# A change to a kernel

A Trainium2 kernel in raw Bass. Each change is traced through the code before it is run; then its result is given, and at the end why.

## The inputs

The reference program's inputs, by name, type and shape:

~~~text
L0_attn_x: float32 [8, 512, 256]
L0_attn_W_attn: float32 [256, 768]
L0_attn_b_attn: float32 [768]
L0_attn_W_proj: float32 [256, 256]
L0_attn_b_proj: float32 [256]
L0_attn_bias_table: float32 [32, 16]
L0_ffn_Wg: float32 [8, 256]
L0_ffn_W1: float32 [8, 512, 256]
L0_ffn_b1: float32 [8, 512]
L0_ffn_A1: float32 [8, 16, 256]
L0_ffn_B1: float32 [8, 512, 16]
L0_ffn_W2: float32 [8, 256, 512]
L0_ffn_b2: float32 [8, 256]
L0_ffn_A2: float32 [8, 16, 512]
L0_ffn_B2: float32 [8, 256, 16]
L0_ffn_W3: float32 [8, 512, 256]
L0_ffn_b3: float32 [8, 512]
L0_ffn_A3: float32 [8, 16, 256]
L0_ffn_B3: float32 [8, 512, 16]
L0_c: float32 [8, 256]
L0_wmod: float32 [256, 1536]
~~~

## The kernel

This version passes the check below. Parts that the changes do not touch are left out, as marked.

~~~python
from contextlib import ExitStack
import numpy as np
import concourse.bass as bass
from concourse import mybir
F32 = mybir.dt.float32
F32R = mybir.dt.float32r
I32 = mybir.dt.int32
U32 = mybir.dt.uint32
ALU = mybir.AluOpType
ACT = mybir.ActivationFunctionType
AX = mybir.AxisListType
P = 128
B, T, C = 8, 512, 256
H = 16
D = C // H
E, R, HID = 8, 16, 512
TT = T // P
KC = C // P
HK = HID // P
HH = H // 2
# ... lines 21 to 24 left out
FT = 256
REGION = B * T + 2 * FT
# ... lines 27 to 30 left out
P_AT = {3: 0, 2: 512, 1: 896, 0: 1152}
TR_AT = {0: (0, 0), 1: (1, 0), 3: (1, 384), 2: (2, 0)}
PT_AT = {0: 0, 1: 512, 3: 896, 2: 1024}
TR_SLOT = [(0, 512), (512, 512), (1024, 256)]
NPROB = 1280
STEPS = H
AUX_PRO = ["hT0", "hT1", "q", "k"]
# ... lines 38 to 55 left out
    before = step_tasks(kind, i, [AUX_MID]) if place else step_tasks(kind, i - 1, [AUX_END])
# ... lines 57 to 60 left out
    pro, first, loop, last = len(AUX_PRO), len(tasks("first")), len(tasks("loop")), len(tasks("last"))
# ... lines 62 to 100 left out
def setup(nc, sem, w_attn, b_qk, b_v, w_proj, b_proj, bias_table, onehot, wg, cT, wmod, mod_d, k):
    with ExitStack() as ctx:
        def sb(name, shape, dt=F32):
            return ctx.enter_context(nc.sbuf_tensor(name, shape, dt))
# ... lines 105 to 108 left out
        bv_col = sb("bv_col", [P, KC])
        wm_rows = sb("wm_rows", [P, KC, 4, C])
        sign = sb("sign", [B, 2, C])
# ... lines 112 to 117 stand in the diff
        mod_ps = ctx.enter_context(nc.psum_tensor("mod_ps", [P, 512], F32))
        row_ps = ctx.enter_context(nc.psum_tensor("row_ps", [P, 2, 512], F32))
# ... lines 120 to 127 stand in the diff
        def _(sp):
            sp.dma_start(table[0:NBUCKET, :], bias_table).then_inc(loaded, 16)
            sp.dma_start(oh_line[:], onehot).then_inc(loaded, 16)
# ... lines 131 to 133 left out
            sp.dma_start(k.bqk[:], b_qk.rearrange("(m p) -> p m", p=P), allow_slow_non_contiguous=True).then_inc(loaded, 16)
            sp.dma_start(bv_col[:], b_v.rearrange("(m p) -> p m", p=P), allow_slow_non_contiguous=True).then_inc(loaded, 16)
# ... lines 136 to 146 left out
        def _(pe):
# ... lines 148 to 153 left out
            for part in range(2):
                for m in range(KC):
                    col = (part * KC + m) * B
                    for kc in range(KC):
                        mm = pe.matmul(mod_ps[:, col:col + B], wmod_cols[:, kc, part * C + m * P:part * C + (m + 1) * P],
                                       k.sc[:, kc, :], start=(kc == 0), stop=(kc == KC - 1))
            mm.then_inc(mod_made, 1)
            for n in range(2):
                for kc in range(KC):
                    mm = pe.matmul(row_ps[0:B, n, :], k.sc[:, kc, :], wm_rows[:, kc, 2 * n:2 * n + 2, :].rearrange("p a n -> p (a n)"),
                                   start=(kc == 0), stop=(kc == KC - 1))
            mm.then_inc(rows_made, 1)
            for kc in range(KC):
                mm = pe.matmul(bv_ps[0:1, 0:C], bv_col[:, kc:kc + 1], k.wp[:, kc, :], start=(kc == 0), stop=(kc == KC - 1))
            mm.then_inc(bv_made, 1)
        @block.scalar
        def _(act):
# ... lines 171 to 173 left out
            nc.scalar.mul(k.bqk[:, 0:KC], k.bqk[:, 0:KC], D ** -0.5).then_inc(scaled, 1)
# ... lines 175 to 178 left out
        def _(dve):
            v = nc.vector
            v.memset(table[NBUCKET:NBUCKET + 1, :], MASKED).then_inc(masked, 1)
# ... lines 182 to 188 stand in the diff
            dve.wait_ge(mod_made, 1)
            v.tensor_copy(k.mod_c[:, 0, :, :], mod_ps[:, 0:KC * B].rearrange("p (k b) -> p k b", k=KC))
            v.tensor_scalar(k.mod_c[:, 1, :, :], mod_ps[:, KC * B:2 * KC * B].rearrange("p (k b) -> p k b", k=KC),
                            1.0, None, ALU.add)
            dve.wait_ge(bv_made, 1)
            v.tensor_tensor(k.bp_row[:], k.bp_row[:], bv_ps[0:1, 0:C], ALU.add).then_inc(bp_step, 1)
            v.memset(k.bp_parts[:].bitcast(F32), 0.0).then_inc(bp_step, 1)
# ... lines 196 to 209 left out
            v.tensor_tensor(mod_g, sign[:], mod_g, ALU.mult).then_inc(g_signed, 1)
            dve.wait_ge(g_signed, 1)
            v.scalar_tensor_tensor(out=mod_g, in0=mod_g, scalar=0.25, in1=sign[:], op0=ALU.max, op1=ALU.mult
                                   ).then_inc(rows_step, 1)
        @block.gpsimd
        def _(pool):
            g = nc.gpsimd
# ... lines 217 to 222 stand in the diff
            g.affine_select(k.before[:], k.ones[:], [[1, P]], ALU.is_gt, 0.0, base=0, channel_multiplier=-1)
class Kept:
    pass
def attention(nc, sem, x, line_d, qk_d, x1_d, rows_d, mod_d, k):
    with ExitStack() as ctx:
        def sb(name, shape, dt=F32):
            return ctx.enter_context(nc.sbuf_tensor(name, shape, dt))
# ... lines 230 to 249 left out
        rows = sb("rows", [P, TT, C + 2])
        h2 = rows[:, :, 0:C]
        x1 = sb("x1", [P, TT, C])
# ... lines 253 to 267 left out
        slot_b = sb("slot_b", [P, 2 * TT], I32)
        s_bank = [ctx.enter_context(nc.psum_tensor(f"s_bank{i}", [P, 512], F32)) for i in range(4)]
        t_bank = [ctx.enter_context(nc.psum_tensor(f"t_bank{i}", [P, 512], F32)) for i in range(2)]
# ... lines 271 to 277 stand in the diff
        aux_ready, aux_free, hi_done = (sem(n) for n in ("aux_ready", "aux_free", "hi_done"))
        stored = [sem(f"stored{i}") for i in range(2)]
        stacked = [sem(f"stacked{i}") for i in range(2)]
        stats_done, mv_done, var_done, rstd_done, normed = (
            [sem(f"{n}{i}") for i in range(2)] for n in ("stats_done", "mv_done", "var_done", "rstd_done", "normed"))
        mod_b_set, x1_done, h2_scaled, h2_done, rows_named, rows_free = (
            sem(n) for n in ("mod_b_set", "x1_done", "h2_scaled", "h2_done", "rows_named", "rows_free"))
# ... lines 285 to 292 left out
        def _(sp):
            def load_x(b):
                sp.dma_start(xin[:], x[b].rearrange("(t p) c -> p t c", p=P)).then_inc(x_in, 16)
            def stack(kind, b, name):
                i, m = (0 if name[0] == "q" else 1), (1 if name[1:] else 0)
                sp.wait_ge(aux_free, turn_of(kind, b, name) + 1)
                d = qk_d[i][m]
                n = nth_part(kind, b, name)
                sp.dma_start(d[0], part_hi[i][:].bitcast(F32)).then_inc(stored[i], 16)
                sp.dma_start(d[1], part_lo[i][:].bitcast(F32)).then_inc(stored[i], 16)
                sp.wait_ge(stored[i], 32 * n)
                for hh in range(2):
                    for blk in range(4):
                        part = blk % 2 if i == 0 else blk // 2
                        rows = slice(64 * hh + D * blk, 64 * hh + D * (blk + 1))
                        src = d[part].rearrange("(r a d) t -> a d r t", a=2, d=D)[hh]
                        dst = (q_st[m][rows, hh:HH:2, :] if i == 0 else k_st[m][rows, :, :]).bitcast(F32)
                        sp.dma_start(dst, src).then_inc(stacked[i], 16)
# ... lines 311 to 318 left out
            def load_bias(g):
# ... lines 320 to 323 left out
                sp.dma_start(k.bias_w[:, heads, :], skewed[:, :, 0:T]).then_inc(bias_in, 16)
            sp.sem_inc(x1_kept, 16)
            load_x(0)
            load_bias(0)
            sp.wait_ge(cleared, 4)
            stack("pro", 0, "q")
# ... lines 330 to 335 stand in the diff
                    load_x(b + 1)
                for i in range(STEPS):
                    if i == 2 and kind != "first":
# ... lines 339 to 347 left out
        def _(pe):
            def task(kind, b, name):
                turn = turn_of(kind, b, name)
# ... lines 351 to 354 left out
                if name[:2] == "hT":
                    kc = int(name[-1])
                    pe.wait_ge(normed[0], bb + 1)
                    for tt in range(TT):
                        mm = pe.transpose(aux[:, tt * P:(tt + 1) * P], xin[:, tt, kc * P:(kc + 1) * P], k.ident[:])
                elif name in ("q", "q1", "k", "k1"):
                    col = (C if name[0] == "k" else 0) + m * P
                    for kc in range(KC):
                        mm = pe.matmul(aux[:, :], k.wa[:, kc, col:col + P], h_t[:, kc, :], start=(kc == 0), stop=(kc == KC - 1))
# ... lines 364 to 697 left out
        def _(pool):
            g = nc.gpsimd
            def normalise(i, n, src, dst):
# ... lines 701 to 708 left out
                for tt in range(TT):
                    ins = g.tensor_scalar(dst[:, tt, :], src[:, tt, :], mv[i][:, tt, 0:1], rstd[i][:, tt:tt + 1],
# ... lines 711 to 714 left out
            def after(kind, b):
# ... lines 716 to 728 left out
                pool.wait_ge(slot_done, p + 1)
                pool.wait_ge(g2_done, p + 1)
                pool.nop(nofuse=True)
# ... lines 732 to 737 stand in the diff
                    g.indirect_dma_start(rows_d, bass.IndirectOffsetOnAxis(ap=slot_b[:, n:n + 1].bitcast(U32), axis=0),
                                         rows[:, n % TT, :], None).then_inc(scattered, 16)
                pool.wait_ge(kept, p + 1)
                pool.wait_ge(scattered, 16 * 2 * TT * (p + 1))
                pool.sem_inc(rows_free, 1)
            pool.sem_inc(rows_free, 1)
# ... lines 744 to 746 left out
            def body(kind, b):
                if kind in ("first", "loop"):
                    pool.wait_ge(aux_free, start_turn(kind, b))
                    pool.nop(nofuse=True)
                    set_mod_b(b + 1)
                    normalise(0, b + 2, xin, xin)
# ... lines 753 to 759 stand in the diff
        raw = [sb(f"raw{i}", [P, 6, HID]) for i in range(2)]
# ... lines 761 to 767 stand in the diff
        second = sb("second", [P, 2])
        names = sb("names", [P, 2, 2])
        goal = sb("goal", [P, 2], I32)
        x_hi = sb("x_hi", [P, KC, FT], F32R)
        x_lo = sb("x_lo", [P, KC, FT], F32R)
        silu = sb("silu", [P, HK, FT])
        g_full = sb("g_full", [P, HK, FT])
# ... lines 775 to 782 stand in the diff
        n_tiles = sb("n_tiles", [P, E], I32)
# ... lines 784 to 800 stand in the diff
            for e in range(E):
                n.append(eng.value_load(n_tiles[0:1, e:e + 1], min_val=1, max_val=B * T // FT))
                base.append(eng.snap(base[-1] + n[-1]))
            return n, base
        block = ctx.enter_context(nc.Block())
# ... lines 806 to 836 stand in the diff
                sp.wait_ge(turned, g + 1)
# ... lines 838 to 950 stand in the diff
            dve.sem_inc(y_read, 1)
# ... lines 952 to 962 stand in the diff
                                ALU.subtract).then_inc(x_split, 1)
# ... lines 964 to 1056 stand in the diff
                act.wait_ge(res_done, b + 1)
# ... lines 1058 to 1068 stand in the diff
            keep(B - 1)
            for i in range(2):
                act.wait_ge(res_kept[i], 16 * (B // 2))
        @block.vector
        def _(dve):
            v = nc.vector
            for b in range(B):
# ... lines 1076 to 1095 stand in the diff
        def sem(name):
            return ctx.enter_context(nc.semaphore(name))
        def sb(inner, name, shape, dt=F32):
            return inner.enter_context(nc.sbuf_tensor(name, shape, dt))
        line_d = dram("line_d", [H, P, LIN + 1])
# ... lines 1101 to 1112 stand in the diff
            k.iota_e = sb(inner, "iota_e", [P, TT, E])
            k.region = sb(inner, "region", [P, TT, E])
            k.neghalf = sb(inner, "neghalf", [P, TT])
# ... lines 1116 to 1118 left out
            k.wg_sb = sb(inner, "wg_sb", [P, KC, E])
            k.bqk = sb(inner, "bqk", [P, 2 * KC])
            k.bp_parts = sb(inner, "bp_parts", [P, C], F32R)
# ... lines 1122 to 1135 stand in the diff
    from concourse import bacc
# ... lines 1137 to 1150 stand in the diff
            for name, a in arrays.items()}
    out = nc.dram_tensor("out_x", [B, T, C], F32, kind="ExternalOutput").ap()
    build(nc, out=out, **args)
    result = run_bass_kernel_spmd(nc, [arrays], core_ids=[0])
    return result.results[0]["out_x"]
~~~

## The check

Each version is built for the chip and then run in the instruction-level simulator with its race detector on. The run must end, and the outputs must be finite and agree with the reference within bounds. A version can fail by a data race, a semaphore race, a deadlock, NaN or inf, wrong values, a read of memory that it has not written, or a refusal by the build. The simulator fills memory that was never written with NaN and refuses most reads of bytes that still belong to an earlier tile.

## Change 1, to the kernel above

~~~diff
--- before.py
+++ after.py
@@ -112,6 +112,7 @@
         mod_rows = sb("mod_rows", [B, 4, C])
         mod_g = mod_rows[:, 0:4:3, :]
         token_i = sb("token_i", [P, TT], I32)
+        pad_i = sb("pad_i", [P, 2, 2], I32)
         iota_i = sb("iota_i", [P, TT, E], I32)
         region_i = sb("region_i", [P, TT, E], I32)
         line_ps = ctx.enter_context(nc.psum_tensor("line_ps", [P, 2, 512], F32))
@@ -120,8 +121,8 @@
         bv_ps = ctx.enter_context(nc.psum_tensor("bv_ps", [P, 512], F32))
         loaded, masked, silu_done, line_made, rows_made, rows_step, rows_kept = (
             sem(n) for n in ("loaded", "masked", "silu_done", "line_made", "rows_made", "rows_step", "rows_kept"))
-        mod_made, bv_made, scaled, ones_set, iotas, bp_step, g_signed = (
-            sem(n) for n in ("mod_made", "bv_made", "scaled", "ones_set", "iotas", "bp_step", "g_signed"))
+        mod_made, bv_made, scaled, ones_set, iotas, bp_step, g_signed, pad_cleared = (
+            sem(n) for n in ("mod_made", "bv_made", "scaled", "ones_set", "iotas", "bp_step", "g_signed", "pad_cleared"))
         block = ctx.enter_context(nc.Block())
         NLOAD = 10 + 4 * KC
         @block.sync
@@ -182,7 +183,11 @@
             v.memset(k.carry[:], 0.0)
             v.memset(k.neghalf[:], -0.5)
             v.memset(k.to_next[:], float(T))
-            dve.wait_ge(iotas, 3)
+            dve.wait_ge(iotas, 4)
+            for n, pad in enumerate((k.padding, k.preset)):
+                v.memset(pad[:], 0.0).then_inc(pad_cleared, 1)
+                dve.wait_ge(pad_cleared, n + 1)
+                v.tensor_copy(pad[:, :, C], pad_i[:, n, :])
             v.tensor_copy(k.token[:], token_i[:])
             v.tensor_copy(k.iota_e[:], iota_i[:])
             v.tensor_copy(k.region[:], region_i[:])
@@ -217,6 +222,7 @@
             g.iota(iota_i[:], [[0, TT], [1, E]], base=0, channel_multiplier=0).then_inc(iotas, 1)
             g.iota(region_i[:], [[0, TT], [REGION, E]], base=0, channel_multiplier=0).then_inc(iotas, 1)
             g.iota(token_i[:], [[P, TT]], base=-T, channel_multiplier=1).then_inc(iotas, 1)
+            g.iota(pad_i[:], [[FT, 2], [P, 2]], base=2 * B * T, channel_multiplier=1).then_inc(iotas, 1)
             g.memset(k.ones[:], 1.0).then_inc(ones_set, 1)
             pool.wait_ge(ones_set, 1)
             g.affine_select(k.ident[:], k.ones[:], [[1, P]], ALU.is_equal, 0.0, base=0, channel_multiplier=-1)
@@ -271,7 +277,8 @@
         y_bank = ctx.enter_context(nc.psum_tensor("y_bank", [P, 512], F32))
         aux = ctx.enter_context(nc.psum_tensor("aux", [P, 512], F32))
         cleared = sem("cleared")
-        x_in, xr_in, x1_kept, scattered, bias_in = (sem(n) for n in ("x_in", "xr_in", "x1_kept", "scattered", "bias_in"))
+        x_in, xr_in, x1_kept, scattered, bias_in, preset_in = (
+            sem(n) for n in ("x_in", "xr_in", "x1_kept", "scattered", "bias_in", "preset_in"))
         lines_out = [sem(f"lines_out{i}") for i in range(4)]
         scored, biased, exped, transposed = (sem(n) for n in ("scored", "biased", "exped", "transposed"))
         pt_dve, pt_act, pv_done, y_copied, y_recip = (sem(n) for n in ("pt_dve", "pt_act", "pv_done", "y_copied", "y_recip"))
@@ -330,6 +337,9 @@
             stack("pro", 0, "k")
             for g in range(1, 4):
                 load_bias(g)
+            for e in range(E):
+                sp.dma_start(rows_d[e * REGION + FT:e * REGION + 2 * FT, :].rearrange("(u p) c -> p u c", p=P), k.preset[:]
+                             ).then_inc(preset_in, 16)
             def body(kind, b):
                 if kind in ("first", "loop"):
                     sp.wait_ge(aux_free, start_turn(kind, b))
@@ -732,6 +742,7 @@
                 g.tensor_copy(rows[:, :, C + 1], idxf[:, 0, :]).then_inc(rows_named, 1)
                 g.tensor_copy(k.gates_all[:, bass.ds(p, 1), :], gates[:].rearrange("p n t -> p (n t)").unsqueeze(1)
                               ).then_inc(kept, 1)
+                pool.wait_ge(preset_in, 16 * E)
                 pool.wait_ge(rows_named, p + 1)
                 pool.nop(nofuse=True)
                 for n in range(2 * TT):
@@ -753,7 +764,7 @@
                 if kind != "first":
                     after(kind, b)
             each_batch(pool, body)
-def experts(nc, sem, w1, w3, w2, a1, a3, a2, lb1, lb3, lb2, b1, b3, b2, rows_d, y_d, k):
+def experts(nc, sem, w_all, a_all, lb_all, b13_all, b2, rows_d, y_d, x1_d, mod_d, k):
     with ExitStack() as ctx:
         def sb(name, shape, dt=F32):
             return ctx.enter_context(nc.sbuf_tensor(name, shape, dt))
@@ -761,7 +772,7 @@
         w_hi = [sb(f"w_hi{i}", [P, 6, HID], F32R) for i in range(2)]
         w_lo = [sb(f"w_lo{i}", [P, 6, HID], F32R) for i in range(2)]
         a_diag = sb("a_diag", [P, E, 2 * C + HID])
-        lb_all = sb("lb_all", [P, 2 * HID + C])
+        lb = sb("lb", [P, 2 * HID + C])
         b13 = sb("b13", [P, 2, E, HK])
         b2_rows = sb("b2_rows", [P, E, C])
         tile_in = sb("tile_in", [P, 2, C + 2])
@@ -775,8 +786,6 @@
         g_hi = sb("g_hi", [P, HK, FT], F32R)
         g_lo = sb("g_lo", [P, HK, FT], F32R)
         y_sb = sb("y_sb", [P, 2, C])
-        padding = sb("padding", [P, 2, C + 2])
-        pad_i = sb("pad_i", [P, 2], I32)
         cnt = sb("cnt", [P, E], I32)
         cnt_up = sb("cnt_up", [P, E], I32)
         cnt_sh = sb("cnt_sh", [P, E], I32)
@@ -784,17 +793,16 @@
         h_bank = [ctx.enter_context(nc.psum_tensor(f"h_bank{i}", [P, 512], F32)) for i in range(4)]
         yb = [ctx.enter_context(nc.psum_tensor(f"yb{i}", [P, 512], F32)) for i in range(2)]
         turn_bank = ctx.enter_context(nc.psum_tensor("turn_bank", [P, 512], F32))
-        cnt_bank = ctx.enter_context(nc.psum_tensor("cnt_bank", [P, 512], F32))
-        pads_named, lora_in, diag_clear, counted, cnt_read, cnt_done, padded = (
-            sem(n) for n in ("pads_named", "lora_in", "diag_clear", "counted", "cnt_read", "cnt_done", "padded"))
+        fold_bank = ctx.enter_context(nc.psum_tensor("fold_bank", [P, 512], F32))
+        cnt_bank = fold_bank
+        biases_in, x1_in, first_in, lora_in, diag_clear, rest_clear, counted, cnt_read, cnt_done, padded = (
+            sem(n) for n in ("biases_in", "x1_in", "first_in", "lora_in", "diag_clear", "rest_clear", "counted", "cnt_read", "cnt_done", "padded"))
         raw_in = [sem(f"raw_in{i}") for i in range(2)]
         folded, merged, split_hi, split_done = (sem(n) for n in ("folded", "merged", "split_hi", "split_done"))
         rows_in, turned, x_hi_done, x_split = (sem(n) for n in ("rows_in", "turned", "x_hi_done", "x_split"))
         names_taken, second_done, goal_set = (sem(n) for n in ("names_taken", "second_done", "goal_set"))
         h_ready, silu_ready, h_read, g_hi_done, g_split, y_ready, y_read, y_kept, y_gone = (
             sem(n) for n in ("h_ready", "silu_ready", "h_read", "g_hi_done", "g_split", "y_ready", "y_read", "y_kept", "y_gone"))
-        NRAW = 6
-        NLORA = 6 + 3 * E
         def tile_counts(eng):
             eng.wait_ge(cnt_done, 4)
             n, base = [], [0]
@@ -806,31 +814,18 @@
         @block.sync
         def _(sp):
             def load_weights(e):
-                i = e % 2
-                for kc in range(KC):
-                    sp.dma_start(raw[i][:, kc, :], w1[e, kc * P:(kc + 1) * P, :]).then_inc(raw_in[i], 16)
-                    sp.dma_start(raw[i][:, KC + kc, :], w3[e, kc * P:(kc + 1) * P, :]).then_inc(raw_in[i], 16)
-                for j in range(2):
-                    sp.dma_start(raw[i][:, 4 + j, :].rearrange("p (a c) -> p a c", a=2),
-                                 w2[e, 2 * j * P:2 * (j + 1) * P, :].rearrange("(a p) c -> p a c", p=P)).then_inc(raw_in[i], 16)
+                sp.dma_start(raw[e % 2][:], w_all[e]).then_inc(raw_in[e % 2], 16)
+            def load_low(e):
+                rows = slice(R * e, R * (e + 1))
+                sp.dma_start(a_diag[rows, e, :], a_all[rows, :]).then_inc(lora_in if e else first_in, 16)
             load_weights(0)
-            for n, src in enumerate((b1, b3)):
-                sp.dma_start(b13[:, n, :, :], src.rearrange("e (m p) -> p e m", p=P), allow_slow_non_contiguous=True
-                             ).then_inc(lora_in, 16)
-            sp.dma_start(b2_rows[:], b2.rearrange("e c -> (e c)").partition_broadcast(P).rearrange("p (e c) -> p e c", e=E)
-                         ).then_inc(lora_in, 16)
-            sp.dma_start(lb_all[:, 0:HID], lb1).then_inc(lora_in, 16)
-            sp.dma_start(lb_all[:, HID:2 * HID], lb3).then_inc(lora_in, 16)
-            sp.dma_start(lb_all[:, 2 * HID:2 * HID + C], lb2).then_inc(lora_in, 16)
+            sp.dma_start(lb[:], lb_all).then_inc(first_in, 16)
             sp.wait_ge(diag_clear, 1)
-            for e in range(E):
-                rows = slice(R * e, R * (e + 1))
-                for src, at, w in ((a1, 0, C), (a3, C, C), (a2, 2 * C, HID)):
-                    sp.dma_start(a_diag[rows, e, at:at + w], src[rows, :]).then_inc(lora_in, 16)
+            load_low(0)
             n, base = tile_counts(sp)
             for e in range(E):
                 last = sp.value_load(cnt[0:1, e:e + 1], min_val=0, max_val=B * T)
-                sp.dma_start(rows_d[bass.ds(last + e * REGION, FT), :].rearrange("(u p) c -> p u c", p=P), padding[:]
+                sp.dma_start(rows_d[bass.ds(last + e * REGION, FT), :].rearrange("(u p) c -> p u c", p=P), k.padding[:]
                              ).then_inc(padded, 16)
             sp.wait_ge(padded, 16 * E)
             def load_rows(first_row, g):
@@ -838,113 +833,142 @@
                 sp.wait_ge(names_taken, g + 1)
                 sp.dma_start(tile_in[:], rows_d[bass.ds(first_row, FT), :].rearrange("(u p) c -> p u c", p=P)
                              ).then_inc(rows_in, 16)
+            load_rows(0, 0)
+            sp.dma_start(b13[:], b13_all).then_inc(biases_in, 16)
+            sp.dma_start(b2_rows[:], b2.rearrange("e c -> (e c)").partition_broadcast(P).rearrange("p (e c) -> p e c", e=E)
+                         ).then_inc(biases_in, 16)
+            load_weights(1)
+            sp.wait_ge(rest_clear, 1)
+            for e in range(1, E):
+                load_low(e)
+            for b in range(B):
+                sp.dma_start(k.x1_all[:, b, :, :], x1_d[b].rearrange("(t p) c -> p t c", p=P)).then_inc(x1_in, 16)
+                sp.dma_start(k.gb_all[:, b, :], mod_d[b:b + 1, 3 * C:4 * C].partition_broadcast(P)).then_inc(x1_in, 16)
             for e in range(E):
-                if e + 1 < E:
-                    if e:
-                        sp.wait_ge(split_done, e)
-                    load_weights(e + 1)
-                with sp.Fori(0, n[e]) as i:
+                if e:
+                    load_rows(e * REGION, base[e])
+                if e + 2 < E:
+                    sp.wait_ge(split_done, e + 1)
+                    load_weights(e + 2)
+                with sp.Fori(1, n[e]) as i:
                     load_rows(i * FT + e * REGION, base[e] + i)
             load_rows(0, base[E])
+            sp.wait_ge(x1_in, 32 * B)
         @block.tensor
         def _(pe):
             pe.matmul(cnt_bank[:, 0:E], k.ones[:], k.carry[:], start=True, stop=True).then_inc(counted, 1)
-            def fold(e):
+            def fold(e, j):
                 if e == 0:
-                    pe.wait_ge(lora_in, 16 * NLORA)
-                if e >= 2:
-                    pe.wait_ge(h_read, 4 * base[e - 1] + 4)
-                for j in range(6):
-                    if j >= 4 or e == 1:
-                        pe.wait_ge(merged, max(6 * e + j - 3, 1) if j >= 4 else 6)
                     bank = h_bank[j % 4]
-                    if j < 4:
-                        mm = pe.matmul(bank[:, :], a_diag[:, e, j * P:(j + 1) * P], lb_all[:, (j // 2) * HID:(j // 2 + 1) * HID],
-                                       start=True, stop=True)
-                    else:
-                        for u in range(2):
-                            mc = 2 * (j - 4) + u
-                            mm = pe.matmul(bank[:, u * C:(u + 1) * C], a_diag[:, e, 2 * C + mc * P:2 * C + (mc + 1) * P],
-                                           lb_all[:, 2 * HID:2 * HID + C], start=True, stop=True)
-                    mm.then_inc(folded, 1)
+                    if j >= 4:
+                        pe.wait_ge(merged, j - 3)
+                else:
+                    bank = fold_bank
+                    pe.wait_ge(merged, 6 * e + j)
+                if e == 0 and j == 0:
+                    pe.wait_ge(first_in, 32)
+                if e == 1 and j == 0:
+                    pe.wait_ge(lora_in, 16 * (E - 1))
+                if j < 4:
+                    mm = pe.matmul(bank[:, :], a_diag[:, e, j * P:(j + 1) * P], lb[:, (j // 2) * HID:(j // 2 + 1) * HID],
+                                   start=True, stop=True)
+                else:
+                    for u in range(2):
+                        mc = 2 * (j - 4) + u
+                        mm = pe.matmul(bank[:, u * C:(u + 1) * C], a_diag[:, e, 2 * C + mc * P:2 * C + (mc + 1) * P],
+                                       lb[:, 2 * HID:2 * HID + C], start=True, stop=True)
+                mm.then_inc(folded, 1)
             def turn():
                 for u in range(2):
                     for kc in range(KC):
                         mm = pe.transpose(turn_bank[:, kc * FT + u * P:kc * FT + (u + 1) * P],
                                           tile_in[:, u, kc * P:(kc + 1) * P], k.ident[:])
                 mm.then_inc(turned, 1)
+            def tile(e, g, folds):
+                hi, lo = w_hi[e % 2], w_lo[e % 2]
+                pe.wait_ge(x_split, g + 1)
+                for m in range(HK):
+                    pe.wait_ge(h_read, 4 * g + (m + 1))
+                    for which in range(2):
+                        parts = [(kc, w, xs) for kc in range(KC) for w, xs in ((hi, x_hi), (hi, x_lo), (lo, x_hi))]
+                        for q, (kc, w, xs) in enumerate(parts):
+                            mm = pe.matmul(h_bank[m][:, which * FT:(which + 1) * FT], w[:, 2 * which + kc, m * P:(m + 1) * P],
+                                           xs[:, kc, :], start=(q == 0), stop=(q == len(parts) - 1))
+                    mm.then_inc(h_ready, 1)
+                    if folds:
+                        fold(e + 1, m)
+                pe.wait_ge(rows_in, 16 * g + 32)
+                turn()
+                pe.wait_ge(y_read, g + 1)
+                for m in range(HK):
+                    pe.wait_ge(g_split, 4 * g + (m + 1))
+                    for u in range(2):
+                        for q, (gs, w) in enumerate(((g_hi, hi), (g_lo, hi), (g_hi, lo))):
+                            mm = pe.matmul(yb[u][:, 0:C], gs[:, m, u * P:(u + 1) * P],
+                                           w[:, 4 + m // 2, (m % 2) * C:(m % 2 + 1) * C],
+                                           start=(m == 0 and q == 0), stop=(m == HK - 1 and q == 2))
+                    if m == HK - 1:
+                        mm.then_inc(y_ready, 1)
+                    if folds and m % 2 == 1:
+                        fold(e + 1, 4 + m // 2)
             pe.sem_inc(turned, 1)
             pe.sem_inc(y_ready, 1)
             n, base = tile_counts(pe)
-            fold(0)
+            for j in range(6):
+                fold(0, j)
             pe.wait_ge(rows_in, 16)
             turn()
             for e in range(E):
-                if e + 1 < E:
-                    fold(e + 1)
-                    pe.wait_ge(merged, 6 * (e + 2))
                 pe.wait_ge(split_done, e + 1)
-                hi, lo = w_hi[e % 2], w_lo[e % 2]
-                with pe.Fori(0, n[e]) as i:
-                    g = base[e] + i
-                    pe.wait_ge(x_split, g + 1)
-                    for m in range(HK):
-                        pe.wait_ge(h_read, 4 * g + (m + 1))
-                        for which in range(2):
-                            parts = [(kc, w, xs) for kc in range(KC) for w, xs in ((hi, x_hi), (hi, x_lo), (lo, x_hi))]
-                            for q, (kc, w, xs) in enumerate(parts):
-                                mm = pe.matmul(h_bank[m][:, which * FT:(which + 1) * FT], w[:, 2 * which + kc, m * P:(m + 1) * P],
-                                               xs[:, kc, :], start=(q == 0), stop=(q == len(parts) - 1))
-                        mm.then_inc(h_ready, 1)
-                    pe.wait_ge(rows_in, 16 * g + 32)
-                    turn()
-                    pe.wait_ge(y_read, g + 1)
-                    for m in range(HK):
-                        pe.wait_ge(g_split, 4 * g + (m + 1))
-                        for u in range(2):
-                            for q, (gs, w) in enumerate(((g_hi, hi), (g_lo, hi), (g_hi, lo))):
-                                mm = pe.matmul(yb[u][:, 0:C], gs[:, m, u * P:(u + 1) * P],
-                                               w[:, 4 + m // 2, (m % 2) * C:(m % 2 + 1) * C],
-                                               start=(m == 0 and q == 0), stop=(m == HK - 1 and q == 2))
-                    mm.then_inc(y_ready, 1)
+                tile(e, base[e], e + 1 < E)
+                with pe.Fori(1, n[e]) as i:
+                    tile(e, base[e] + i, False)
         @block.scalar
         def _(act):
             n, base = tile_counts(act)
+            def split_high(e, j):
+                act.wait_ge(merged, 6 * e + j + 1)
+                nc.scalar.copy(w_hi[e % 2][:, j, :], raw[e % 2][:, j, :]).then_inc(split_hi, 1)
             def take_high(g):
                 act.wait_ge(turned, g + 2)
                 nc.scalar.copy(x_hi[:], turn_bank[:, :].rearrange("p (k t) -> p k t", k=KC)).then_inc(x_hi_done, 1)
+            def tile(e, g, splits):
+                for m in range(HK + 1):
+                    if m < HK:
+                        act.wait_ge(h_ready, 4 * g + (m + 1))
+                        act.wait_ge(h_read, 4 * g + (m + 1))
+                        nc.scalar.activation(silu[:, m, :], h_bank[m][:, 0:FT], ACT.Silu, bias=b13[:, 0, e, m:m + 1]
+                                             ).then_inc(silu_ready, 1)
+                    if m:
+                        if m == 1:
+                            act.wait_ge(y_ready, g + 1)
+                        act.wait_ge(h_read, 4 * g + (m + 4))
+                        nc.scalar.copy(g_hi[:, m - 1, :], g_full[:, m - 1, :]).then_inc(g_hi_done, 1)
+                        if splits:
+                            split_high(e + 1, m - 1)
+                take_high(g + 1)
+                if splits:
+                    split_high(e + 1, 4)
+                    split_high(e + 1, 5)
+            for j in range(6):
+                split_high(0, j)
             take_high(0)
-            act.wait_ge(lora_in, 16 * NLORA)
+            act.wait_ge(biases_in, 32)
             for e in range(E):
-                with act.Fori(0, n[e]) as i:
-                    g = base[e] + i
-                    for m in range(HK + 1):
-                        if m < HK:
-                            act.wait_ge(h_ready, 4 * g + (m + 1))
-                            act.wait_ge(h_read, 4 * g + (m + 1))
-                            nc.scalar.activation(silu[:, m, :], h_bank[m][:, 0:FT], ACT.Silu, bias=b13[:, 0, e, m:m + 1]
-                                                 ).then_inc(silu_ready, 1)
-                        if m:
-                            if m == 1:
-                                act.wait_ge(y_ready, g + 1)
-                            act.wait_ge(h_read, 4 * g + (m + 4))
-                            nc.scalar.copy(g_hi[:, m - 1, :], g_full[:, m - 1, :]).then_inc(g_hi_done, 1)
-                    take_high(g + 1)
+                tile(e, base[e], e + 1 < E)
+                with act.Fori(1, n[e]) as i:
+                    tile(e, base[e] + i, False)
         @block.vector
         def _(dve):
             v = nc.vector
-            v.memset(padding[:, :, 0:C], 0.0)
-            dve.wait_ge(pads_named, 1)
-            v.tensor_copy(padding[:, :, C], pad_i[:])
-            v.memset(padding[:, :, C + 1], 0.0)
-            v.memset(a_diag[:], 0.0).then_inc(diag_clear, 1)
+            v.memset(a_diag[:, 0, :], 0.0).then_inc(diag_clear, 1)
             dve.wait_ge(counted, 1)
             v.tensor_copy(cnt[:], cnt_bank[:, 0:E])
             v.tensor_scalar(cnt_up[:], cnt_bank[:, 0:E], float(FT - 1), None, ALU.add).then_inc(cnt_done, 1)
             dve.wait_ge(cnt_done, 1)
             v.tensor_scalar(cnt_sh[:], cnt_up[:], FT.bit_length() - 1, None, ALU.logical_shift_right).then_inc(cnt_done, 1)
             dve.wait_ge(cnt_done, 2)
-            v.tensor_scalar(n_tiles[:], cnt_sh[:], 1.0, None, ALU.max).then_inc(cnt_done, 1)
+            v.tensor_scalar(n_tiles[:], cnt_sh[:], 2.0, None, ALU.max).then_inc(cnt_done, 1)
             dve.wait_ge(cnt_done, 3)
             dve.sem_inc(cnt_done, 1)
             dve.sem_inc(h_read, 4)
@@ -952,11 +976,12 @@
             dve.sem_inc(y_gone, 1)
             dve.sem_inc(names_taken, 1)
             n, base = tile_counts(dve)
-            def merge(e):
-                dve.wait_ge(raw_in[e % 2], 16 * NRAW * (e // 2 + 1))
-                for j in range(6):
-                    dve.wait_ge(folded, 6 * e + j + 1)
-                    v.tensor_tensor(raw[e % 2][:, j, :], raw[e % 2][:, j, :], h_bank[j % 4][:, :], ALU.add).then_inc(merged, 1)
+            def merge(e, j):
+                if j == 0:
+                    dve.wait_ge(raw_in[e % 2], 16 * (e // 2 + 1))
+                dve.wait_ge(folded, 6 * e + j + 1)
+                bank = fold_bank if e else h_bank[j % 4]
+                v.tensor_tensor(raw[e % 2][:, j, :], raw[e % 2][:, j, :], bank[:, :], ALU.add).then_inc(merged, 1)
             def take_low(g):
                 dve.wait_ge(x_hi_done, g + 1)
                 v.tensor_tensor(x_lo[:], turn_bank[:, :].rearrange("p (k t) -> p k t", k=KC), x_hi[:].bitcast(F32),
@@ -964,93 +989,92 @@
             def take_names(g):
                 dve.wait_ge(x_hi_done, g + 1)
                 v.tensor_copy(names[:], tile_in[:, :, C:C + 2]).then_inc(names_taken, 1)
-            merge(0)
+            def tile(e, g, merges):
+                for m in range(HK + 1):
+                    if m < HK:
+                        dve.wait_ge(silu_ready, 4 * g + (m + 1))
+                        v.scalar_tensor_tensor(out=g_full[:, m, :], in0=h_bank[m][:, FT:2 * FT], scalar=b13[:, 1, e, m:m + 1],
+                                               in1=silu[:, m, :], op0=ALU.add, op1=ALU.mult).then_inc(h_read, 1)
+                    if m:
+                        dve.wait_ge(g_hi_done, 4 * g + m)
+                        v.tensor_tensor(g_lo[:, m - 1, :], g_full[:, m - 1, :], g_hi[:, m - 1, :].bitcast(F32), ALU.subtract
+                                        ).then_inc(g_split, 1)
+                        if merges:
+                            merge(e + 1, m - 1)
+                dve.wait_ge(y_gone, g + 1)
+                dve.wait_ge(names_taken, g + 2)
+                v.tensor_scalar(second[:], names[:, :, 1], float(e), float(B * T), ALU.not_equal, ALU.mult
+                                ).then_inc(second_done, 1)
+                dve.wait_ge(second_done, g + 1)
+                v.tensor_tensor(goal[:], second[:], names[:, :, 0], ALU.add).then_inc(goal_set, 1)
+                take_low(g + 1)
+                dve.wait_ge(goal_set, g + 1)
+                take_names(g + 1)
+                if merges:
+                    merge(e + 1, 4)
+                dve.wait_ge(y_ready, g + 2)
+                for u in range(2):
+                    ins = v.tensor_tensor(y_sb[:, u, :], yb[u][:, 0:C], b2_rows[:, e, :], ALU.add)
+                ins.then_inc(y_read, 1)
+                if merges:
+                    merge(e + 1, 5)
+            for j in range(6):
+                merge(0, j)
+            for j in range(6):
+                dve.wait_ge(split_hi, j + 1)
+                ins = v.tensor_tensor(w_lo[0][:, j, :], raw[0][:, j, :], w_hi[0][:, j, :].bitcast(F32), ALU.subtract)
+            ins.then_inc(split_done, 1)
             take_low(0)
             take_names(0)
             for e in range(E):
-                if e + 1 < E:
-                    merge(e + 1)
-                with dve.Fori(0, n[e]) as i:
-                    g = base[e] + i
-                    for m in range(HK + 1):
-                        if m < HK:
-                            dve.wait_ge(silu_ready, 4 * g + (m + 1))
-                            v.scalar_tensor_tensor(out=g_full[:, m, :], in0=h_bank[m][:, FT:2 * FT], scalar=b13[:, 1, e, m:m + 1],
-                                                   in1=silu[:, m, :], op0=ALU.add, op1=ALU.mult).then_inc(h_read, 1)
-                        if m:
-                            dve.wait_ge(g_hi_done, 4 * g + m)
-                            v.tensor_tensor(g_lo[:, m - 1, :], g_full[:, m - 1, :], g_hi[:, m - 1, :].bitcast(F32), ALU.subtract
-                                            ).then_inc(g_split, 1)
-                    dve.wait_ge(y_gone, g + 1)
-                    dve.wait_ge(names_taken, g + 2)
-                    v.tensor_scalar(second[:], names[:, :, 1], float(e), float(B * T), ALU.not_equal, ALU.mult
-                                    ).then_inc(second_done, 1)
-                    dve.wait_ge(second_done, g + 1)
-                    v.tensor_tensor(goal[:], second[:], names[:, :, 0], ALU.add).then_inc(goal_set, 1)
-                    take_low(g + 1)
-                    dve.wait_ge(goal_set, g + 1)
-                    take_names(g + 1)
-                    dve.wait_ge(y_ready, g + 2)
-                    for u in range(2):
-                        ins = v.tensor_tensor(y_sb[:, u, :], yb[u][:, 0:C], b2_rows[:, e, :], ALU.add)
-                    ins.then_inc(y_read, 1)
+                tile(e, base[e], e + 1 < E)
+                with dve.Fori(1, n[e]) as i:
+                    tile(e, base[e] + i, False)
         @block.gpsimd
         def _(pool):
             g = nc.gpsimd
-            g.iota(pad_i[:], [[P, 2]], base=2 * B * T, channel_multiplier=1).then_inc(pads_named, 1)
+            g.memset(a_diag[:, 1:E, :], 0.0).then_inc(rest_clear, 1)
             n, base = tile_counts(pool)
-            def split(e):
-                i = e % 2
-                pool.wait_ge(merged, 6 * (e + 1))
-                if e >= 2:
-                    pool.wait_ge(y_ready, base[e - 1] + 1)
-                    pool.nop(nofuse=True)
-                for j in range(6):
-                    ins = g.tensor_copy(w_hi[i][:, j, :], raw[i][:, j, :])
-                ins.then_inc(split_hi, 1)
-                pool.wait_ge(split_hi, e + 1)
-                for j in range(6):
-                    ins = g.tensor_tensor(w_lo[i][:, j, :], raw[i][:, j, :], w_hi[i][:, j, :].bitcast(F32), ALU.subtract)
-                ins.then_inc(split_done, 1)
-            split(0)
+            def scatter(t):
+                pool.wait_ge(goal_set, t + 1)
+                pool.wait_ge(y_read, t + 2)
+                pool.nop(nofuse=True)
+                for u in range(2):
+                    g.indirect_dma_start(y_d, bass.IndirectOffsetOnAxis(ap=goal[:, u:u + 1].bitcast(U32), axis=0),
+                                         y_sb[:, u, :], None).then_inc(y_kept, 16)
+                pool.wait_ge(y_kept, 32 * t + 32)
+                pool.sem_inc(y_gone, 1)
             for e in range(E):
+                scatter(base[e])
                 if e + 1 < E:
-                    split(e + 1)
-                with pool.Fori(0, n[e]) as i:
-                    t = base[e] + i
-                    pool.wait_ge(goal_set, t + 1)
-                    pool.wait_ge(y_read, t + 2)
-                    pool.nop(nofuse=True)
-                    for u in range(2):
-                        g.indirect_dma_start(y_d, bass.IndirectOffsetOnAxis(ap=goal[:, u:u + 1].bitcast(U32), axis=0),
-                                             y_sb[:, u, :], None).then_inc(y_kept, 16)
-                    pool.wait_ge(y_kept, 32 * t + 32)
-                    pool.sem_inc(y_gone, 1)
-def combine(nc, sem, x1_d, y_d, mod_d, out, k):
+                    i = (e + 1) % 2
+                    for j in range(6):
+                        pool.wait_ge(split_hi, 6 * (e + 1) + j + 1)
+                        ins = g.tensor_tensor(w_lo[i][:, j, :], raw[i][:, j, :], w_hi[i][:, j, :].bitcast(F32), ALU.subtract)
+                    ins.then_inc(split_done, 1)
+                with pool.Fori(1, n[e]) as i:
+                    scatter(base[e] + i)
+def combine(nc, sem, y_d, out, k):
     with ExitStack() as ctx:
         def sb(name, shape, dt=F32):
             return ctx.enter_context(nc.sbuf_tensor(name, shape, dt))
-        y12 = [sb(f"y12_{i}", [P, 2, TT, C]) for i in range(2)]
-        gb_row = [sb(f"gb_row{i}", [P, C]) for i in range(2)]
-        x1 = [sb(f"x1_of{i}", [P, TT, C]) for i in range(2)]
+        y12 = [sb(f"y12_{i}", [P, 2, TT, C]) for i in range(4)]
         first = [sb(f"first{i}", [P, TT, C]) for i in range(2)]
         mixed = [sb(f"mixed{i}", [P, TT, C]) for i in range(2)]
         scaled = [sb(f"scaled_mix{i}", [P, TT, C]) for i in range(2)]
         res = [sb(f"res{i}", [P, TT, C]) for i in range(2)]
-        y_in, x1_in, res_kept = ([sem(f"{n}{i}") for i in range(2)] for n in ("y_in", "x1_in", "res_kept"))
+        y_in = [sem(f"y_in{i}") for i in range(4)]
+        res_kept = [sem(f"res_kept{i}") for i in range(2)]
         weighted, mix_done, mix_scaled, res_done = (sem(n) for n in ("weighted", "mix_done", "mix_scaled", "res_done"))
         block = ctx.enter_context(nc.Block())
         @block.sync
         def _(sp):
             for b in range(B):
-                i = b % 2
-                if b >= 2:
-                    sp.wait_ge(res_done, b - 1)
+                if b >= 4:
+                    sp.wait_ge(mix_done, b - 3)
                 for n in range(2):
                     at = n * B * T + b * T
-                    sp.dma_start(y12[i][:, n, :, :], y_d[at:at + T, :].rearrange("(t p) c -> p t c", p=P)).then_inc(y_in[i], 16)
-                sp.dma_start(gb_row[i][:], mod_d[b:b + 1, 3 * C:4 * C].partition_broadcast(P)).then_inc(x1_in[i], 16)
-                sp.dma_start(x1[i][:], x1_d[b].rearrange("(t p) c -> p t c", p=P)).then_inc(x1_in[i], 16)
+                    sp.dma_start(y12[b % 4][:, n, :, :], y_d[at:at + T, :].rearrange("(t p) c -> p t c", p=P)).then_inc(y_in[b % 4], 16)
         @block.scalar
         def _(act):
             def keep(b):
@@ -1058,11 +1082,11 @@
                 act.dma_start(out[b].rearrange("(t p) c -> p t c", p=P), res[b % 2][:]).then_inc(res_kept[b % 2], 16)
             for b in range(B):
                 i = b % 2
-                act.wait_ge(y_in[i], 32 * (b // 2 + 1))
+                act.wait_ge(y_in[b % 4], 32 * (b // 4 + 1))
                 if b >= 2:
                     act.wait_ge(mix_done, b - 1)
                 for tt in range(TT):
-                    ins = nc.scalar.activation(first[i][:, tt, :], y12[i][:, 0, tt, :], ACT.Copy, scale=k.gates_all[:, b, tt:tt + 1])
+                    ins = nc.scalar.activation(first[i][:, tt, :], y12[b % 4][:, 0, tt, :], ACT.Copy, scale=k.gates_all[:, b, tt:tt + 1])
                 ins.then_inc(weighted, 1)
                 if b:
                     keep(b - 1)
@@ -1076,20 +1100,19 @@
                 i = b % 2
                 dve.wait_ge(weighted, b + 1)
                 for tt in range(TT):
-                    ins = v.scalar_tensor_tensor(out=mixed[i][:, tt, :], in0=y12[i][:, 1, tt, :],
+                    ins = v.scalar_tensor_tensor(out=mixed[i][:, tt, :], in0=y12[b % 4][:, 1, tt, :],
                                                  scalar=k.gates_all[:, b, TT + tt:TT + tt + 1], in1=first[i][:, tt, :],
                                                  op0=ALU.mult, op1=ALU.add)
                 ins.then_inc(mix_done, 1)
-                dve.wait_ge(x1_in[i], 32 * (b // 2 + 1))
                 dve.wait_ge(mix_done, b + 1)
-                v.tensor_tensor(scaled[i][:], mixed[i][:], gb_row[i][:].unsqueeze(1).to_broadcast([P, TT, C]), ALU.mult
+                v.tensor_tensor(scaled[i][:], mixed[i][:], k.gb_all[:, b:b + 1, :].to_broadcast([P, TT, C]), ALU.mult
                                 ).then_inc(mix_scaled, 1)
                 if b >= 2:
                     dve.wait_ge(res_kept[i], 16 * (b // 2))
                 dve.wait_ge(mix_scaled, b + 1)
-                v.tensor_tensor(res[i][:], scaled[i][:], x1[i][:], ALU.add).then_inc(res_done, 1)
+                v.tensor_tensor(res[i][:], scaled[i][:], k.x1_all[:, b, :, :], ALU.add).then_inc(res_done, 1)
 def build(nc, x, w_attn, b_qk, b_v, w_proj, b_proj, bias_table, onehot, wg, cT, wmod,
-          w1, w3, w2, a1, a3, a2, lb1, lb3, lb2, b1, b3, b2, out):
+          w_all, a_all, lb_all, b13_all, b2, out):
     with ExitStack() as ctx:
         def dram(name, shape, dt=F32):
             return nc.dram_tensor(name, shape, dt, kind="Internal").ap()
@@ -1101,12 +1124,13 @@
         qk_d = [[dram(f"qk_d{i}{m}", [2, P, T]) for m in range(2)] for i in range(2)]
         x1_d = dram("x1_d", [B, T, C])
         rows_d = dram("rows_d", [E * REGION, C + 2])
-        y_d = dram("y_d", [3 * B * T + FT, C])
+        y_d = dram("y_d", [3 * B * T + 2 * FT, C])
         mod_d = dram("mod_d", [B, 4 * C])
         k = Kept()
         k.ident = sb(ctx, "ident", [P, P])
         k.ones = sb(ctx, "ones", [P, P])
         k.carry = sb(ctx, "carry", [P, E])
+        k.padding = sb(ctx, "padding", [P, 2, C + 2])
         k.gates_all = sb(ctx, "gates_all", [P, B, 2 * TT])
         with ExitStack() as inner:
             k.before = sb(inner, "before", [P, P])
@@ -1122,14 +1146,18 @@
             k.ones_r = sb(inner, "ones_r", [P, P], F32R)
             k.bp_row = sb(inner, "bp_row", [1, C])
             k.sc = sb(inner, "sc", [P, KC, B])
+            k.preset = sb(inner, "preset", [P, 2, C + 2])
             k.line = sb(inner, "line", [H, LIN])
             k.token = sb(inner, "token", [P, TT])
             k.to_next = sb(inner, "to_next", [P, TT])
             k.mod_c = sb(inner, "mod_c", [P, 2, KC, B])
             setup(nc, sem, w_attn, b_qk, b_v, w_proj, b_proj, bias_table, onehot, wg, cT, wmod, mod_d, k)
             attention(nc, sem, x, line_d, qk_d, x1_d, rows_d, mod_d, k)
-        experts(nc, sem, w1, w3, w2, a1, a3, a2, lb1, lb3, lb2, b1, b3, b2, rows_d, y_d, k)
-        combine(nc, sem, x1_d, y_d, mod_d, out, k)
+        with ExitStack() as inner:
+            k.x1_all = sb(inner, "x1_all", [P, B, TT, C])
+            k.gb_all = sb(inner, "gb_all", [P, B, C])
+            experts(nc, sem, w_all, a_all, lb_all, b13_all, b2, rows_d, y_d, x1_d, mod_d, k)
+            combine(nc, sem, y_d, out, k)
 def kernel(L0_attn_x, L0_attn_W_attn, L0_attn_b_attn, L0_attn_W_proj, L0_attn_b_proj, L0_attn_bias_table,
            L0_ffn_Wg, L0_ffn_W1, L0_ffn_b1, L0_ffn_A1, L0_ffn_B1, L0_ffn_W2, L0_ffn_b2, L0_ffn_A2, L0_ffn_B2,
            L0_ffn_W3, L0_ffn_b3, L0_ffn_A3, L0_ffn_B3, L0_c, L0_wmod):
@@ -1137,14 +1165,17 @@
     from concourse.bass_utils import run_bass_kernel_spmd
     def t(a, *axes):
         return np.transpose(np.asarray(a), axes)
+    w_in = np.stack([t(L0_ffn_W1, 0, 2, 1), t(L0_ffn_W3, 0, 2, 1)], 1).reshape(E, 2 * KC, P, HID)
+    w_out = t(L0_ffn_W2, 0, 2, 1).reshape(E, 2, 2, P, C).transpose(0, 1, 3, 2, 4).reshape(E, 2, P, 2 * C)
+    w_all = np.concatenate([w_in, w_out], 1).transpose(0, 2, 1, 3)
+    a_all = np.concatenate([np.reshape(a, (E * R, -1)) for a in (L0_ffn_A1, L0_ffn_A3, L0_ffn_A2)], 1)
+    lb_all = np.concatenate([t(a, 0, 2, 1).reshape(E * R, -1) for a in (L0_ffn_B1, L0_ffn_B3, L0_ffn_B2)], 1)
+    b13_all = np.stack([L0_ffn_b1, L0_ffn_b3]).reshape(2, E, HK, P).transpose(3, 0, 1, 2)
     arrays = dict(
         x=L0_attn_x, w_attn=L0_attn_W_attn, b_qk=L0_attn_b_attn[:2 * C], b_v=L0_attn_b_attn[2 * C:],
         w_proj=L0_attn_W_proj, b_proj=L0_attn_b_proj, bias_table=L0_attn_bias_table, onehot=constants(),
         wg=t(L0_ffn_Wg, 1, 0), cT=t(L0_c, 1, 0), wmod=L0_wmod,
-        w1=t(L0_ffn_W1, 0, 2, 1), w3=t(L0_ffn_W3, 0, 2, 1), w2=t(L0_ffn_W2, 0, 2, 1),
-        a1=np.reshape(L0_ffn_A1, (E * R, C)), a3=np.reshape(L0_ffn_A3, (E * R, C)), a2=np.reshape(L0_ffn_A2, (E * R, HID)),
-        lb1=t(L0_ffn_B1, 0, 2, 1).reshape(E * R, HID), lb3=t(L0_ffn_B3, 0, 2, 1).reshape(E * R, HID),
-        lb2=t(L0_ffn_B2, 0, 2, 1).reshape(E * R, C), b1=L0_ffn_b1, b3=L0_ffn_b3, b2=L0_ffn_b2)
+        w_all=w_all, a_all=a_all, lb_all=lb_all, b13_all=b13_all, b2=L0_ffn_b2)
     arrays = {f"in_{name}": np.ascontiguousarray(a) for name, a in arrays.items()}
     nc = bacc.Bacc("TRN2", target_bir_lowering=False, num_devices=1)
     args = {name[3:]: nc.dram_tensor(name, a.shape, mybir.dt.from_np(a.dtype), kind="ExternalInput").ap()
~~~

### Trace

1. Hunks in order.
- Setup: adds `pad_i [P,2,2]` and `pad_cleared`, and raises the `iotas` wait from 3 to 4. DVE fills `k.padding` and `k.preset`; Pool gains one iota.
- Attention: adds `preset_in`. SP writes `k.preset` to rows FT..2FT of each region in `rows_d`, and Pool waits 128 before its scatters.
- Experts: packed weights, `lb`, and `fold_bank` shared with `cnt_bank`. New semaphores are `first_in`, `biases_in`, `x1_in`, `rest_clear`. At least two tiles per expert, first tile peeled, folds/merges/splits for e+1 placed inside it. High splits move to ACT.
- Combine: `y12` four deep; x1 and gate rows come from `k.x1_all` and `k.gb_all`.
- Build/host: `y_d` gains FT rows, SBUF scopes change, arrays are packed.

2. Setup pads. The four Pool iotas all increment `iotas`, so 4 covers `pad_i`. For n=0 the memset raises `pad_cleared` to 1, DVE waits 1, then copies column C; n=1 waits 2. Both write-after-write pairs are held by a wait. Column C+1 stays 0. All of this ends inside the setup block, before SP reads the tiles.

3. Is a pad name out of bounds? Names are 8192 + n*256 + u*128 + p. With e≠0, `second` adds 4096, so the largest goal is 12288+511 = 12799. `y_d` has 3*4096+512 = 12800 rows. Within a tile, padding uses offsets 0..255 and preset 256..511, so one indirect DMA meets no duplicate.

4. Does the forced second tile read unwritten rows? With count 0, `k.padding` fills 0..255 and preset fills 256..511. With count 100, padding fills 100..355 and preset leaves 356..511. With 256, padding covers 256..511. With 300, two tiles end at 512 and padding reaches 555. Count 4096 pads to 4352, inside REGION 4608. Could preset overwrite real rows? Pool does `wait_ge(preset_in, 16 * E)` before scattering, and all eight DMAs must land for 128. SP issues them in its prologue, before any batch body, so no printed wait makes a cycle.

5. Host layout. `w_in` becomes (E,4,128,512), index 2*which+kc. `w_out` is (E,2,128,512) with two row blocks side by side. Concatenated and transposed this is [E,P,6,512], as `raw` and the `w[:, 4 + m // 2, ...]` read expect. `a_all` is 128x1024 in order A1, A3, A2; `lb_all` is 128x1280; `b13_all` is [P,2,E,HK]. All shapes match.

6. `a_diag`. DVE clears expert 0 and signals `diag_clear`; SP then loads low(0). `first_in` reaches 32 only when lb and low(0) have both landed. Pool clears 1..7, SP waits `rest_clear`, and `lora_in` counts seven DMAs; `fold(1,0)` waits 112. The zeroed parts are ordered through SP. ACT waits `biases_in` 32 before its first Silu, and DVE inherits it through `silu_ready`.

7. Expert 0 prologue. PE folds 0..3 into h_bank 0..3, and folds 4 and 5 wait `merged` 1 and 2. DVE merges six, ACT copies each after `merged` j+1, and DVE subtracts after `split_hi` j+1. `split_done` becomes 1. PE waits that before reusing h_bank, so all merges are behind it.

8. First tile, e=0, g=0: does the shared fold bank lock up?
- PE m=0: `h_read` starts at 4, so 1 passes; `h_ready` 1. fold(1,0) needs `merged` 6, present; `folded` 7.
- PE m=1: `h_ready` 2 comes before fold(1,1), which needs 7. DVE at m=1 needs `silu_ready` 2 and `g_hi_done` 1. ACT gives both, with `y_ready` 1 preset and `h_read` 5. DVE then does merge(1,0), giving 7.
- m=2 and m=3 repeat with 8 and 9; merge(1,3) at DVE's m=4 gives 10.
- PE turns tile 1 after `rows_in` 32. fold(1,4) needs 10. `y_ready` 2 is attached before fold(1,5), which needs 11.
- DVE runs take_low(1) once `turned` is 3, and merge(1,4) gives 11. It then takes y and performs merge(1,5) to reach 12. ACT's last two splits wait 11 and 12. No cycle.

9. SP order. It issues rows 0, weights 1, then waits `split_done` 1, which needs no later row. It then loads weights 2 and row tile 1 (`turned` 2, `names_taken` 2). For e=1 it loads the first tile of region 1, then waits 2. Pool gives that after scatter(0) and `split_hi` 12, all from tile 0. Row base[1]+1 is loaded after that, and PE asks for it only inside tile(1). Middle e=3 waits 4, which comes from expert 2's first tile; that tile needs row base[2]+1, loaded in the preceding SP loop. The last weight load at e=5 waits 6. n is at least 2, so every loop from 1 has its trip.

10. Is `split_done`, now raised by DVE once and Pool seven times, ambiguous? Pool's first increment follows `split_hi` 7, hence `merged` 7, which DVE makes after its own increment. The Trainium skill's PSUM page states that the VectorE queue is strict FIFO. The increments are ordered.

11. Reuse of weights. Does `split_high(e+1, 0)` overwrite w_hi while expert e-1 reads it? ACT first waited `h_ready` of tile base[e], behind the older y matmuls; the Trainium skill's TensorE page says matmuls complete in program order. Pool's w_lo write inherits this from `split_hi`. raw[e%2] is reloaded only after `split_done` e+1, behind the ACT and Pool reads (for expert 0, the ACT and DVE reads). Each `raw_in` has one DMA in flight, and merge(2) waits 32.

12. PSUM. h_bank 4, yb 2, turn 1, fold 1 make eight banks. The count read precedes `cnt_done` 4, which PE waits before folding. Every fold for e≥1 waits the preceding merge, so PE and DVE never meet in that bank.

13. SBUF in experts. Kept tiles 3376, x1_all and gb_all 40960, weights 73728, a_diag 32768, lb 5120, biases 8448, tile_in and small tiles about 2.2 KB, activations and y_sb 22528. The sum is about 189 KB, below the roughly 213 KB usable. Attention grows by 4128 bytes; its total cannot be formed because its tiles are left out.

14. Combine. y12[b%4] is refilled for b=4 after `mix_done` 1, which also follows ACT's `weighted` 1. `y_in[0]` then needs 64. The removed x1 waits are replaced by SP's `wait_ge(x1_in, 32 * B)`: 16 DMAs make 256 before that block ends, and the enclosing scope keeps both tiles alive. Broadcast shapes are [P,TT,C].

15. Pool scatter and DVE share `goal` and `y_sb` as before: `y_gone` t+1 gates tile t's goal. Splitting between scatters only delays this; step 8 shows that its inputs do not depend on the next scatter.

16. No fault is found. The riskiest access is the single fold bank inside the pipelined tile, closed by `pe.wait_ge(merged, 6 * e + j)` with every merge reachable. The remaining doubt is attention's unseen SBUF total. The forecast is a pass.

Verdict before the run: it passes the check (chance of passing: 86 in 100).

### Result

The version passed the check.

## Why change 1 passed

A near version failed with a semaphore race:

~~~text
SemaphoreRace: SP (I-4672) waits for semaphore $177 diag_clear >= 1, which can be met by Pool (I-8984) (incremented it to 1) and also by DVE (I-8019) (incremented it to 2): on hardware the wait may pass after either.
~~~

From that version to this one:

~~~diff
--- before.py
+++ after.py
@@ -796,6 +796,6 @@
         fold_bank = ctx.enter_context(nc.psum_tensor("fold_bank", [P, 512], F32))
         cnt_bank = fold_bank
-        biases_in, x1_in, lora_in, diag_clear, counted, cnt_read, cnt_done, padded = (
-            sem(n) for n in ("biases_in", "x1_in", "lora_in", "diag_clear", "counted", "cnt_read", "cnt_done", "padded"))
+        biases_in, x1_in, first_in, lora_in, diag_clear, rest_clear, counted, cnt_read, cnt_done, padded = (
+            sem(n) for n in ("biases_in", "x1_in", "first_in", "lora_in", "diag_clear", "rest_clear", "counted", "cnt_read", "cnt_done", "padded"))
         raw_in = [sem(f"raw_in{i}") for i in range(2)]
         folded, merged, split_hi, split_done = (sem(n) for n in ("folded", "merged", "split_hi", "split_done"))
@@ -818,7 +818,7 @@
             def load_low(e):
                 rows = slice(R * e, R * (e + 1))
-                sp.dma_start(a_diag[rows, e, :], a_all[rows, :]).then_inc(lora_in, 16)
+                sp.dma_start(a_diag[rows, e, :], a_all[rows, :]).then_inc(lora_in if e else first_in, 16)
             load_weights(0)
-            sp.dma_start(lb[:], lb_all).then_inc(lora_in, 16)
+            sp.dma_start(lb[:], lb_all).then_inc(first_in, 16)
             sp.wait_ge(diag_clear, 1)
             load_low(0)
@@ -839,5 +839,5 @@
                          ).then_inc(biases_in, 16)
             load_weights(1)
-            sp.wait_ge(diag_clear, 2)
+            sp.wait_ge(rest_clear, 1)
             for e in range(1, E):
                 load_low(e)
@@ -866,6 +866,8 @@
                     bank = fold_bank
                     pe.wait_ge(merged, 6 * e + j)
-                if j == 0:
-                    pe.wait_ge(lora_in, 16 * (e + 2))
+                if e == 0 and j == 0:
+                    pe.wait_ge(first_in, 32)
+                if e == 1 and j == 0:
+                    pe.wait_ge(lora_in, 16 * (E - 1))
                 if j < 4:
                     mm = pe.matmul(bank[:, :], a_diag[:, e, j * P:(j + 1) * P], lb[:, (j // 2) * HID:(j // 2 + 1) * HID],
@@ -1032,5 +1034,5 @@
         def _(pool):
             g = nc.gpsimd
-            g.memset(a_diag[:, 1:E, :], 0.0).then_inc(diag_clear, 1)
+            g.memset(a_diag[:, 1:E, :], 0.0).then_inc(rest_clear, 1)
             n, base = tile_counts(pool)
             def scatter(t):
~~~

The change splits the clearing of `a_diag` between two engines that nothing orders: DVE clears expert 0, Pool clears experts 1 to 7. SP must load `a_all` into expert 0's part only after DVE's clear, and into the rest only after Pool's. This version gives each clear its own semaphore with one increment. `sp.wait_ge(diag_clear, 1)` can be met only by `v.memset(a_diag[:, 0, :], 0.0).then_inc(diag_clear, 1)`, and `sp.wait_ge(rest_clear, 1)` only by Pool's memset.

In the near version Pool's memset also incremented `diag_clear`, and SP waited for 1 and later for 2. The message says that SP's `diag_clear >= 1` can be met by Pool (I-8984), which raised it to 1, and also by DVE (I-8019), which raised it to 2. `load_low(0)` could then go out before DVE's clear, which could wipe the freshly loaded rows or meet the DMA in the same bytes (likely; not run on a chip). The wait for 2 was sound for the later experts, since it needs both clears.

The deciding rule comes from the message: where a wait is for only one engine's increment, its threshold must not be reachable by a different engine's unordered increment. Before the change a single DVE memset cleared all of `a_diag`, so `diag_clear` had one producer.

The trace in hindsight. The forecast was right. Step 6 carried the decisive place: DVE signals `diag_clear`, Pool signals `rest_clear`, and SP waits on each before the loads that depend on it. It did not ask what a shared name would do; step 10 put that question only to `split_done`, and answered it soundly through `merged` 7 and the strict FIFO of VectorE.

Recounted: `first_in` 32, `lora_in` 112, `x1_in` 256, largest goal 12799 against 12800 rows, experts' SBUF 189152 bytes, attention's growth 4128 bytes, eight PSUM banks.

The attention SBUF total rested on left-out tiles, and the successful build settles it.

To carry over. When one clear is divided between two engines and a DMA waits for only one part, check that the semaphore's threshold cannot be met by the other engine's increment.
